# A change to a kernel

A Trainium2 kernel in raw Bass. Each change is traced through the code before it is run; then its result is given, and at the end why.

## The inputs

From the reference program:

~~~python
kernel_name = 'mk_sandwich_d1_jaxref_r8_e9c993'
~~~

The reference program's inputs, by name, type and shape:

~~~text
L0_attn_x: float32 [16, 512, 128]
L0_attn_wq_lat: float32 [128, 32]
L0_attn_wk_lat: float32 [128, 32]
L0_attn_wv_lat: float32 [128, 32]
L0_attn_wq_heads: float32 [32, 128]
L0_attn_wk_heads: float32 [32, 128]
L0_attn_wv_heads: float32 [32, 128]
L0_attn_w_proj: float32 [128, 128]
L0_attn_b_proj: float32 [128]
L0_ffn_Ws1: float32 [128, 512]
L0_ffn_bs1: float32 [512]
L0_ffn_Ws2: float32 [256, 128]
L0_ffn_bs2: float32 [128]
L0_ffn_We1: float32 [12, 128, 768]
L0_ffn_be1: float32 [12, 768]
L0_ffn_We2: float32 [12, 384, 128]
L0_ffn_be2: float32 [12, 128]
L0_ffn_Wr: float32 [128, 12]
L0_ffn_br: float32 [12]
~~~

## The kernel

This version passes the check below. Parts that the changes do not touch are left out, as marked.

~~~python
from contextlib import ExitStack
import concourse.bass as bass
from concourse import mybir
ALU = mybir.AluOpType
ACT = mybir.ActivationFunctionType
AX = mybir.AxisListType.X
F32 = mybir.dt.float32
BF16 = mybir.dt.bfloat16
I32 = mybir.dt.int32
P = 128
B, T, C = 16, 512, 128
NT = T // P
TILES = B * NT
LAT, HEADS, HD = 32, 16, 8
QUADS = B * HEADS // 4
# ... lines 16 to 19 left out
RT = 2 * P
# ... lines 21 to 23 left out
ROW = C + 2
# ... lines 25 to 32 left out
ROOM = B * T + RT
EXTRA = ROUTED - 2 * B * T // RT
BLANKS = (EXTRA + E) * RT // P
CHUNKS = HR // P
H_BANKS = 4
# ... lines 38 to 42 left out
def wait_apart(engine, sem, value, passed):
    engine.wait_ge(sem, value)
    engine.sem_inc(passed, 1)
def ge(engine, sem, value):
    if not (isinstance(value, int) and value <= 0):
        engine.wait_ge(sem, value)
# ... lines 49 to 60 stand in the diff
def projects(gs):
    return 0 <= gs and gs // 4 + EARLY < B
def present(kind, gs):
    if kind == "gap":
        return False
    if kind == "project":
        return projects(gs)
    return 0 <= gs + AHEAD[kind] < QUADS
def pair_at(gs, kind, n):
    return 2 * ((sum(len(items(k)) for k in range(FIRST, gs)) + items(gs).index((kind, n))) % RING)
# ... lines 71 to 76 stand in the diff
    dve.wait_ge(sem, done)
    dve.tensor_scalar(v, var, EPS, None, ALU.add).then_inc(sem, 1)
    dve.wait_ge(sem, done + 1)
    dve.tensor_scalar(half.bitcast(I32), v.bitcast(I32), 1, None, ALU.arith_shift_right).then_inc(sem, 1)
    dve.wait_ge(sem, done + 2)
    dve.tensor_scalar(y.bitcast(I32), half.bitcast(I32), -1.0, float(0x5F3759DF), ALU.mult, ALU.add).then_inc(sem, 1)
def newton(pool, passed, sem, done, y, v, t):
    for _ in range(NEWTON):
        pool.tensor_tensor(t, y, y, ALU.mult).then_inc(sem, 1)
        pool.wait_ge(sem, done + 1)
        pool.tensor_tensor(t, t, v, ALU.mult).then_inc(sem, 1)
        wait_apart(pool, sem, done + 2, passed)
        pool.tensor_scalar(t, t, -0.5, 1.5, ALU.mult, ALU.add).then_inc(sem, 1)
        pool.wait_ge(sem, done + 3)
        pool.tensor_tensor(y, y, t, ALU.mult).then_inc(sem, 1)
        done = done + 4
        pool.wait_ge(sem, done)
def rows_of(vector, n):
    return vector.rearrange("(o n) -> o n", o=1).broadcast_to([P, n])
def build(nc, a, out):
    with ExitStack() as ctx:
        def sb(name, shape, dt=F32):
            return ctx.enter_context(nc.sbuf_tensor(name, shape, dt))
        def sem(name):
            return ctx.enter_context(nc.semaphore(name))
        x_sb = sb("x_sb", [P, TILES, C])
        v_all = sb("v_all", [P, TILES, C])
        y_sb = sb("y_sb", [P, TILES, C])
        ident = sb("ident", [P, P])
        ident_bf = sb("ident_bf", [P, P], BF16)
        mask_q = sb("mask_q", [P, P], BF16)
        ysum = kept_xT = y_sb
        late = v_all[:, TILES - 7:TILES, :].rearrange("p t c -> p (t c)")
# ... lines 110 to 114 left out
        xn = row_area[:, 0:2 * NT * C].rearrange("p (a t c) -> p a t c", a=2, c=C)
# ... lines 116 to 124 left out
        def area(n, count=1):
            return pT_area[:, 1024 * n:1024 * (n + count)]
        blank = pT_area[:, 0:BLANKS * ROW].rearrange("p (r c) -> p r c", c=ROW)
        early = pT_area[:, BLANKS * ROW:]
        st = early[:, 0:6 * TILES].rearrange("p (t k) -> p t k", k=6)
# ... lines 130 to 135 stand in the diff
        v_flat = v_all[:].rearrange("p t c -> p (t c)")
        ycur = v_flat[:, 0:1024].rearrange("p (a t c) -> p a t c", a=2, c=C)
        yT = v_flat[:, 1024:2048].rearrange("p (a t) -> p a t", a=2)
        xn2 = v_flat[:, 2048:3072].rearrange("p (a t c) -> p a t c", a=2, c=C)
        gel = v_flat[:, 3072:4096].rearrange("p (a t) -> p a t", a=2)
        hid = v_flat[:, 4096:6144].rearrange("p (a j t) -> p a j t", a=2, j=2)
        R = 2 * NT
# ... lines 143 to 193 left out
        before = sb("before", [P, P])
# ... lines 195 to 197 left out
        st2 = sb("st2", [P, 2, 2 * NT, 6])
# ... lines 199 to 209 left out
        pad_row = kept[0:1, 2 * ROUTED + 2 * E:2 * ROUTED + 3 * E].bitcast(I32)
        place_cur = sb("place_cur", [P, 4, 2], I32)
        weight_cur = sb("weight_cur", [P, 4, 2])
# ... lines 213 to 220 stand in the diff
        rstd3 = area(9)[:, 15 * R:18 * R].rearrange("p (a t) -> p a t", a=3)
        shift = area(9)[:, 18 * R:21 * R].rearrange("p (a t) -> p a t", a=3)
        rden = sb("rden", [P, 2, NT, 4])
        ps = ctx.enter_context(nc.psum_tensor("ps", [P, 8, 512], F32))
        qk_dram = nc.dram_tensor("qk_dram", [2, B * HEADS, QK_ROWS, T], BF16).ap()
        beT_dram = nc.dram_tensor("beT_dram", [E, P, 7], F32).ap()
        b2_dram = nc.dram_tensor("b2_dram", [3, 2, C], BF16).ap()
        xn2_dram = nc.dram_tensor("xn2_dram", [B * T, C], F32).ap()
        xs_dram = nc.dram_tensor("xs_dram", [E * ROOM + BLANKS * P, ROW], F32).ap()
        ys_dram = nc.dram_tensor("ys_dram", [(2 * TILES + BLANKS) * P, C], F32).ap()
        X_LOADS = ((0, 2), (2, 4), (4, 8), (8, 16))
        s_x = [sem(f"x_loaded{n}") for n in range(len(X_LOADS))]; s_w = sem("w_loaded")
        s_const = sem("const_ready"); s_pstep = sem("pool_step")
        s_latT = sem("latT_done"); s_latT_sb = sem("latT_copied"); s_wmul = sem("w_multiplied"); s_wsb = sem("w_ready")
        s_stats = sem("ln_stats"); s_aggr = sem("ln_moments"); s_root1 = sem("ln_root_steps"); s_xn = sem("xn_ready")
        s_xT = sem("xT_done"); s_xT_sb = sem("xnT_ready"); s_vp = sem("v_projected"); s_vsb = sem("v_ready")
        s_qkp0 = sem("first_qk_projected"); s_first = [[sem(f"first_part{n}_ready{b}") for n in range(3)] for b in range(EARLY)]
        s_r0 = sem("first_rest_ready"); s_first_st = [sem(f"first_parts_stored{b}") for b in range(EARLY)]
        s_qkp = sem("qk_projected"); s_p1 = sem("part1_ready"); s_split = sem("split_steps"); s_parts = [sem(f"parts{n}_stored") for n in range(3)]
        s_qkset = sem("qk_cleared")
        s_ident = sem("ident_ready")
# ... lines 242 to 245 left out
        s_st = sem("scoresT_filled"); s_exp = sem("exp_done"); s_masked = sem("probs_masked"); s_pv = sem("pv_done"); s_outT = sem("outT_ready")
        s_rden = sem("rden_ready"); s_vcur = sem("v_cur_ready")
        s_passed = sem("waits_passed")
# ... lines 249 to 260 left out
        s_tagged = sem("rows_tagged"); s_idx = sem("slots_staged"); s_scat = [sem(f"rows_scattered{n}") for n in range(2)]
        s_cset = sem("counts_cleared"); s_table = sem("table_step"); s_tsum = sem("table_sums"); s_pad = sem("rows_padded")
        s_xs = [sem(f"xs_loaded{n}") for n in range(4)]
# ... lines 264 to 271 stand in the diff
        def skewed(engine, step):
            for n in range(10):
                step(n, n)
            with engine.Fori(5, B // 2 - 1) as it:
# ... lines 276 to 289 left out
        def expert_steps(engine, step):
            for n in range(8):
                step(n, n)
            with engine.Fori(1, (ROUTED - 4) // 8) as it:
                for k in range(8):
                    step(8 + k, 8 * it + k)
# ... lines 296 to 305 stand in the diff
            engine.dma_start(x_sb[:, NT * first:NT * last, :],
                             a["L0_attn_x"][first:last].rearrange("b (t p) c -> p (b t) c", p=P)).then_inc(s_x[n], 16)
        def pad(engine, experts):
            engine.wait_ge(s_table, TABLE_STEPS)
            engine.wait_ge(s_zero, 16)
            for e in experts:
                row = engine.value_load(pad_row[0:1, e:e + 1], min_val=0, max_val=E * ROOM - RT)
                at = E * ROOM + (EXTRA + e) * RT
                engine.dma_start(xs_dram[bass.ds(row, RT)], xs_dram[at:at + RT]).then_inc(s_pad, 16)
        block = ctx.enter_context(nc.Block())
        @block.sync
        def _(sp):
# ... lines 318 to 365 left out
            def step(gs, g):
# ... lines 367 to 378 left out
                if present("max_rows", gs):
                    slot = (gs + 1) % 4
                    sp.wait_ge(s_mT, g + 2)
                    for rg in range(2):
                        sp.dma_start(qk[ROWS * rg + M_ROWS.start:ROWS * rg + M_ROWS.stop, slot, 0].rearrange("p r (q t) -> p (r q) t", t=P),
                                     mT_sb[24 * rg:24 * rg + 24, (gs + 1) % 2, :]).then_inc(s_m[slot], 16)
                q = gs % 4
                if q and projects(gs):
                    heads_at = 4 * (g - q) + EARLY * HEADS
                    if q == 1:
                        wait_apart(sp, s_p1, g - q + 2, s_passed)
                        store_late(heads_at, 0, 0)
                    elif q == 2:
                        wait_apart(sp, s_split, 3 * (g - q) + 4, s_passed)
                        store_late(heads_at, 0, 1)
                        wait_apart(sp, s_p1, g - q + 4, s_passed)
                        store_late(heads_at, 1, 0)
                    else:
                        wait_apart(sp, s_split, 3 * (g - q) + 6, s_passed)
                        store_late(heads_at, 0, 2)
                elif q == 0 and projects(gs - 4):
                    wait_apart(sp, s_split, 3 * g, s_passed)
                    store_late(4 * g + (EARLY - 1) * HEADS, 1, 1)
# ... lines 402 to 408 stand in the diff
            for e in range(E):
                sp.dma_start(we1[:, e * 2 * HR:(e + 1) * 2 * HR], a["L0_ffn_We1"][e]).then_inc(s_we, 16)
            sp.wait_ge(s_beTsb, 1)
# ... lines 412 to 414 left out
            def move_rows(ns, n):
# ... lines 416 to 419 left out
                if 0 <= ns - 6 < B:
                    par, b = (ns - 6) % 2, n - 6
                    wait_apart(sp, s_store[par], 8 * (b - par) + 16, s_passed)
                    if ns - 8 >= 0:
                        wait_apart(sp, s_scat[par], 8 * R * (b - par), s_passed)
# ... lines 425 to 430 left out
            def load_rows(ring, j, row):
                e = sp.value_load(etile[0:1, bass.ds(j, 1)], min_val=0, max_val=E - 1)
                sp.dma_start(xs[:, ring % 4], xs_dram[bass.ds(row, RT), :].rearrange("(h p) c -> p h c", p=P)).then_inc(s_xs[ring % 4], 16)
                sp.dma_start(be_cur[:, ring], beT_dram[bass.ds(e, 1)].rearrange("e p k -> p (e k)")).then_inc(s_xs[ring % 4], 16)
            firsts = [find_rows(j) for j in range(3)]
            sp.wait_ge(s_pad, 16 * E)
            for par in range(2):
                sp.wait_ge(s_scat[par], 8 * R * B)
# ... lines 439 to 441 left out
            def expert_tile(ns, n):
                if ns + 3 < ROUTED:
                    row = find_rows(n + 3)
                    if ns > 0:
                        wait_apart(sp, s_xsT, n, s_passed)
                        wait_apart(sp, s_tag, 2 * n, s_passed)
                    load_rows((ns + 3) % 8, n + 3, row)
            expert_steps(sp, expert_tile)
# ... lines 450 to 464 stand in the diff
            for par in range(2):
                sp.wait_ge(s_out[par], 16 * PAIRS // 2)
        @block.gpsimd
        def _(pool):
            n = 0
            def chain(ins):
                nonlocal n
# ... lines 472 to 474 left out
            chain(pool.memset(ident[:], 0.0))
            pool.affine_select(out=ident[:], in_=ident[:], compare_op=ALU.not_equal, fill=1.0, base=0,
# ... lines 477 to 483 stand in the diff
            pool.memset(all_bf[:], 1.0)
            pool.memset(before[:], 1.0)
            pool.memset(ones[:], 1.0)
            pool.memset(ones_bf[:], 1.0)
            pool.iota(iota_i[:, 0:ROUTED], pattern=[[1, ROUTED]], base=0, channel_multiplier=0)
            pool.iota(iota_i[:, ROUTED:], pattern=[[1, E]], base=-int(FAR), channel_multiplier=0)
# ... lines 490 to 493 left out
            chain(pool.affine_select(out=before[:], in_=before[:], compare_op=ALU.is_gt, fill=0.0, base=0,
                                     pattern=[[1, P]], channel_multiplier=-1))
            pool.tensor_copy(iota_f[:], iota_i[:])
            pool.affine_select(out=mask_q[:], in_=mask_q[:], compare_op=ALU.is_ge, fill=MASKED, base=0,
# ... lines 498 to 519 stand in the diff
            def split_maxima(gs, g):
                buf, done = gs % 2, 4 * (g + 2)
                part_at = [m_part[:, buf, :, k, :] for k in range(3)]
                neg, left = (t[:, buf].rearrange("p (r x) -> p r x", r=2) for t in (m_neg, m_rest))
                ge(pool, s_tm, g + 1)
                wait_apart(pool, s_neg, g + 3, s_passed)
                pool.tensor_copy(part_at[0], neg).then_inc(s_msplit, 1)
                wait_apart(pool, s_msplit, done + 1, s_passed)
                pool.tensor_tensor(left, neg, part_at[0], ALU.subtract).then_inc(s_msplit, 1)
                wait_apart(pool, s_msplit, done + 2, s_passed)
                pool.tensor_copy(part_at[1], left).then_inc(s_msplit, 1)
                wait_apart(pool, s_msplit, done + 3, s_passed)
                pool.tensor_tensor(part_at[2], left, part_at[1], ALU.subtract).then_inc(s_msplit, 1)
            def split_rows(gs, g, k):
# ... lines 534 to 536 left out
                first = g - q
# ... lines 538 to 541 left out
                if what == 0:
                    pool.wait_ge(s_p1, first + 2 * s + 2)
                    ge(pool, s_split, done)
                    ins = pool.tensor_tensor(left, left, part[:, 0, s, 0, :], ALU.subtract)
# ... lines 546 to 552 left out
                else:
# ... lines 554 to 556 left out
                    ins = pool.tensor_tensor(part[:, 0, s, 2, :], left, part[:, 0, s, 1, :], ALU.subtract)
                ins.then_inc(s_split, 2)
            def step(gs, g):
                for n in range(UNITS):
                    if n == UNITS - 1 and present("max", gs):
                        split_maxima(gs, g)
                    if 0 <= gs < QUADS:
                        wait_apart(pool, s_exp, UNITS * g + n + 1, s_passed)
# ... lines 565 to 571 left out
                            masked = mask(unit.rearrange("p (i t) -> p i t", i=4)[:, :, 0:P], 4)
                        masked.then_inc(s_masked, 1)
                    if n in (1, 2) and projects(gs):
# ... lines 575 to 581 stand in the diff
                    src = v_all[:, first:first + 4, 32 * q:32 * q + 32]
                else:
                    src = v_all[:, bass.ds(g + 1 - q, 4), 32 * q:32 * q + 32]
                pool.tensor_copy(v_cur[:, q, :, :, 0:HD], src.rearrange("p t (h d) -> p t h d", d=HD)).then_inc(s_vcur, 1)
            pool.wait_ge(s_vsb, B)
            quad_steps(pool, step)
            def scatter(ns, n):
                if 0 <= ns - 7 < B:
# ... lines 590 to 592 left out
                    wait_apart(pool, s_idx, n - 6, s_passed)
                    for t in range(NT):
                        for k in range(2):
                            at = bass.IndirectOffsetOnAxis(ap=idx_cur[:, par, k, t:t + 1], axis=0)
                            pool.indirect_dma_start(xs_dram, at, rows_cur[k][:, par, t, :], None).then_inc(s_scat[par], 16)
            skewed(pool, scatter)
            def expert_tile(ns, n):
                if ns < ROUTED:
                    pool.wait_ge(s_xs[ns % 4], 32 * (n // 4 + 1) if isinstance(n, int) else 8 * (n - ns % 4) + 32)
                    if ns >= 4:
                        wait_apart(pool, s_yst[ns % 2], 16 * (n - ns % 2) - 32, s_passed)
                    pool.tensor_copy(place_cur[:, ns % 4], xs[:, ns % 4, :, C]).then_inc(s_tag, 1)
                    pool.tensor_copy(weight_cur[:, ns % 4], xs[:, ns % 4, :, C + 1]).then_inc(s_tag, 1)
                if 0 <= ns - 2:
                    pool.wait_ge(s_tag, 2 * n - 2)
                    wait_apart(pool, s_yesb, n - 1, s_passed)
                    for h in range(2):
# ... lines 610 to 624 stand in the diff
                load_x(act, n)
            act.wait_ge(s_latT, 1)
            act.activation(latT[:], ps[0:LAT, 0, 0:3 * P].rearrange("p (n c) -> p n c", n=3), ACT.Copy).then_inc(s_latT_sb, 1)
            act.wait_ge(s_wmul, 1)
            act.activation(w_qkv[:, 0, :], ps[:, 1, 0:C], ACT.Copy, scale=float(HD) ** -0.5)
            act.activation(w_qkv[:, 1:3, :], ps[:, 1, C:3 * C].rearrange("p (n c) -> p n c", n=2), ACT.Copy).then_inc(s_wsb, 1)
            def keep_xT(b):
                act.wait_ge(s_xT, b + 1)
                act.activation(y_flat[:, T * b:T * b + T], ps[:, b % 2, :], ACT.Copy).then_inc(s_xT_sb, 1)
            def keep_v(b):
                act.wait_ge(s_vp, b + 1)
                act.activation(v_all[:, NT * b:NT * b + NT, :], ps[:, 6 + b % 2, :].rearrange("p (t c) -> p t c", c=C),
# ... lines 637 to 639 left out
                    act.wait_ge(s_qkp0, 2 * b + s + 1)
                    act.activation(part[:, b, s, 0, :], ps[:, 2 + 2 * b + s, :], ACT.Copy).then_inc(s_first[b][0], 1)
            def second_parts(b):
# ... lines 643 to 658 stand in the diff
            def copy_rows(gs, g, s):
                first = g - gs % 4
                bank = pair_at(gs, "project", s)
                act.wait_ge(s_qkp, first + 2 * s + 2)
                if gs >= 4:
                    act.wait_ge(s_split, 3 * first - 6 * (1 - s))
                    act.wait_ge(s_parts[0], PARTS[0] // 4 * first)
                else:
                    act.wait_ge(s_first_st[0], sum(PARTS))
                act.activation(rest[:, 0, s, :], ps[:, bank, :], ACT.Copy)
                act.activation(part[:, 0, s, 0, :], ps[:, bank, :], ACT.Copy).then_inc(s_p1, 2)
            def step(gs, g):
                for n in range(UNITS):
                    if 0 <= gs < QUADS:
# ... lines 673 to 685 stand in the diff
                        act.wait_ge(s_tm, g + 2)
                        if gs - 1 >= 0:
                            slot = (gs - 1) % 4
                            act.wait_ge(s_m[slot], 8 * (g - 1 - slot) + 32)
                        act.activation(mT_sb[:, (gs + 1) % 2, :], ps[0:48, pair_at(gs, "max_rows", 0), 0:64].bitcast(BF16),
# ... lines 691 to 696 left out
            act.wait_ge(s_yq, QUADS)
            act.wait_ge(s_vcur, QUADS)
# ... lines 699 to 701 left out
            def shared(ns, n):
# ... lines 703 to 736 left out
                if 0 <= ns - 2 < B:
# ... lines 738 to 743 left out
                    for t in range(NT):
                        last = act.activation(xn2[:, par, t, :], x4[:, t, :], ACT.Identity,
                                              scale=rstd2[:, ns % 2, NT + t:NT + t + 1], bias=shift2[:, ns % 2, t:t + 1])
# ... lines 747 to 760 left out
            def expert_tile(ns, n):
                if ns < ROUTED:
                    for k in range(CHUNKS):
                        act.wait_ge(s_he, CHUNKS * n + k + 1)
                        ring = (CHUNKS * ns + k) % H_BANKS
                        act.activation(gelE[:, ring, :], ps[:, ring, 0:RT], ACT.Gelu,
                                       bias=be_cur[:, ns % 8, 3 + k:4 + k]).then_inc(s_ge, 1)
# ... lines 768 to 771 left out
                if 0 <= ns - 1 < ROUTED:
                    act.wait_ge(s_yeT, n)
                    act.activation(ysT[:, (ns - 1) % 2, :], ps[:, YT_BANK, 0:RT], ACT.Identity,
                                   bias=be_cur[:, (ns - 1) % 8, 6:7]).then_inc(s_yeTsb, 1)
# ... lines 776 to 778 left out
            for n in range(PAIRS):
                par = n % 2
                act.wait_ge(s_shift, 2 * n + 2)
# ... lines 782 to 788 stand in the diff
        def _(pe):
            pe.wait_ge(s_ident, 1)
            pe.wait_ge(s_w, 6 * 16)
            for n in range(3):
                last = pe.transpose(ps[0:LAT, 0, n * P:(n + 1) * P], lat_in[:, n, :], ident[:])
            last.then_inc(s_latT, 1)
            pe.wait_ge(s_latT_sb, 1)
            for n in range(3):
                last = pe.matmul(ps[:, 1, n * C:(n + 1) * C], latT[:, n, :], heads_in[:, n, :], start=True, stop=True)
# ... lines 798 to 804 stand in the diff
                last.then_inc(s_xT, 1)
            def first_qk(b):
                pe.wait_ge(s_xT_sb, b + 1)
                for s in range(2):
                    pe.matmul(ps[:, 2 + 2 * b + s, :], w_qkv[:, s, :], y_flat[:, T * b:T * b + T], start=True, stop=True).then_inc(s_qkp0, 1)
            def project_v(b):
                pe.wait_ge(s_xT_sb, b + 1)
                ge(pe, s_vsb, b - 1)
                for t in range(NT):
                    at = T * b + t * P
# ... lines 815 to 830 left out
            def rows(i, part_of_q, lo, hi, slot, k):
                base = 64 * (i // 2)
                return qk[base:base + k, slot, part_of_q, i % 2, lo:hi]
            def wait_emptied(gs, g, at):
# ... lines 835 to 845 left out
                kind, u = items(gs - back)[n]
# ... lines 847 to 858 left out
            def project(gs, g, s, bank):
                at = g - gs % 4 + EARLY * NT
                xT = (y_sb[:, at:at + NT] if isinstance(at, int) else y_sb[:, bass.ds(at, NT), :]).rearrange("p t c -> p (t c)")
                pe.matmul(ps[:, bank, :], w_qkv[:, s, :], xT, start=True, stop=True).then_inc(s_qkp, 2)
            def scores_by_query(gs, g, u, bank):
                slot = (gs + 2) % 4
# ... lines 865 to 885 left out
            def scores_by_key(gs, g, n, bank):
                slot = gs % 4
                if n == 0:
                    pe.wait_ge(s_m[slot], 8 * (g - slot) + 32)
# ... lines 890 to 896 left out
            def turn_maxima(gs, g, bank):
                wait_apart(pe, s_msplit, 4 * (g + 2), s_passed)
                pe.transpose(ps[0:48, bank, 0:64].bitcast(BF16), m_part[:, (gs + 1) % 2].rearrange("p r n x -> p (r n x)"),
                             ident_bf[:]).then_inc(s_tm, 1)
            def turn_back(gs, g, bank):
                pe.wait_ge(s_outT, g - 1)
                for qt in range(NT):
# ... lines 904 to 924 stand in the diff
                        bank = pair_at(gs, kind, n)
                        wait_emptied(gs, g, at)
                        if kind == "max":
                            scores_by_query(gs, g, n, bank)
                        elif kind == "exp":
                            scores_by_key(gs, g, n, bank)
                        elif kind == "max_rows":
                            turn_maxima(gs, g, bank)
                        elif kind == "project":
# ... lines 934 to 941 stand in the diff
            pe.wait_ge(s_outT, QUADS)
            pe.transpose(ps[:, 4, 0:7 * E], be_rows[:], ident[0:7 * E, 0:7 * E]).then_inc(s_beT, 1)
            def bias(bank, n):
                row = bias_rows[:, n].rearrange("k (o c) -> k o c", o=1).broadcast_to([3, NT, C])
                pe.matmul(ps[:, bank, :], ones_bf[:], row, start=True, stop=False)
# ... lines 947 to 1025 left out
            def expert_tile(ns, n):
                if ns < ROUTED:
# ... lines 1028 to 1030 left out
                    for k in range(CHUNKS):
                        ring = (CHUNKS * ns + k) % H_BANKS
# ... lines 1033 to 1047 left out
                if 0 <= ns - 2 < ROUTED:
                    pe.wait_ge(s_yeTsb, n - 1)
                    ge(pe, s_yesb, n - 2)
                    for h in range(2):
                        last = pe.transpose(ps[:, Y_BANK, h * P:(h + 1) * P], ysT[:, ns % 2, h * P:(h + 1) * P], ident[:])
# ... lines 1053 to 1072 stand in the diff
                dve.wait_ge(s_aggr, k + 1)
                tiles = slice(tiles.start, tiles.stop)
                y, (v, half, t) = rstd1[:, tiles], (root1[:, i, tiles] for i in range(3))
                def then(ins):
                    nonlocal roots
                    roots += 1
                    ins.then_inc(s_root1, 1)
                    dve.wait_ge(s_root1, roots)
                then(dve.tensor_scalar(v, mv1[:, tiles, 1], EPS, None, ALU.add))
                then(dve.tensor_scalar(half.bitcast(I32), v.bitcast(I32), 1, None, ALU.arith_shift_right))
                then(dve.tensor_scalar(y.bitcast(I32), half.bitcast(I32), -1.0, float(0x5F3759DF), ALU.mult, ALU.add))
                for _ in range(NEWTON):
# ... lines 1085 to 1090 stand in the diff
                    dve.tensor_tensor(rest[:, b, s, :], ps[:, 2 + 2 * b + s, :], part[:, b, s, 0, :], ALU.subtract).then_inc(s_r0, 1)
            def third_parts(b):
# ... lines 1093 to 1106 stand in the diff
            dve.tensor_tensor(be_rest[:], be_in[:], be_part[:, 0, :], ALU.subtract).then_inc(s_be, 1)
            dve.wait_ge(s_be, 2)
            dve.tensor_copy(be_part[:, 1, :], be_rest[:]).then_inc(s_be, 1)
            dve.wait_ge(s_be, 3)
            dve.tensor_tensor(be_part[:, 2, :], be_rest[:], be_part[:, 1, :], ALU.subtract).then_inc(s_be, 1)
            def take_maxima(gs, g, u):
                buf, bank = gs % 2, pair_at(gs, "max", u)
                grid = maxima[:, buf]
                to = (grid[:, :, 0, 0:16:5], grid[:, :, 1, 0:16:5], grid[:, :, 0, 11:15], grid[:, :, 1, 11:15], grid[:, :, :, 6:8])[u]
                dve.wait_ge(s_mx, UNITS * (g + 2) + u + 1)
                if u == 0:
                    ge(dve, s_neg, g + 1)
                dve.tensor_reduce(to, ps[:, bank:bank + 2, :].rearrange("p a (j k) -> p a j k", k=P), AX, ALU.max).then_inc(s_mxf, 1)
            def join_maxima(gs, g):
                buf = gs % 2
                ge(dve, s_msplit, 4 * (g + 1))
                dve.wait_ge(s_mxf, UNITS * (g + 3))
# ... lines 1124 to 1148 left out
            def pick_step(ns, n, i):
# ... lines 1150 to 1156 left out
                elif i in (1, 7):
                    ins = dve.tensor_tensor(lowest, source, wide(top[:, k, :]), ALU.is_equal)
                elif i in (2, 8):
                    ins = dve.tensor_tensor(lowest, lowest, numbers, ALU.mult)
                elif i in (3, 9):
                    ins = dve.tensor_reduce(top[:, 2, :], lowest, AX, ALU.min)
                elif i in (4, 10):
                    ins = dve.tensor_tensor(onehot[:, k], numbers, wide(top[:, 2, :]), ALU.is_equal)
                elif i == 5:
                    ins = dve.scalar_tensor_tensor(out=masked, in0=onehot[:, 0], scalar=-HUGE, in1=logit, op0=ALU.mult, op1=ALU.add)
                elif i == 11:
                    ins = dve.tensor_tensor(by_expert(both), onehot[:, 0], onehot[:, 1], ALU.add)
                else:
                    ins = dve.tensor_tensor(top[:, 2, :], top[:, 1, :], top[:, 0, :], ALU.subtract)
                ins.then_inc(s_rt, 1)
            def place_step(ns, n, i):
                done = ROUTE_STEPS // 2 * (n - 6) + PICK_STEPS + i
                dve.wait_ge(s_rt, done)
                if i == 0:
                    dve.wait_ge(s_pref, n - 4)
                    base = rooms[:].rearrange("p (o e) -> p o e", o=1).broadcast_to([P, R, E])
                    ins = dve.tensor_tensor(place, by_expert(ps[:, 7, NT * E:NT * E + R * E]), base, ALU.add)
                elif i in (1, 2):
                    ins = dve.tensor_tensor(chosen[:, i - 1], onehot[:, i - 1], place, ALU.mult)
# ... lines 1181 to 1186 left out
                elif i == 5:
                    ins = dve.tensor_tensor(counted, counted, newly, ALU.add)
# ... lines 1189 to 1195 left out
                else:
                    ins = dve.tensor_tensor(pair_w[:, 1, :], top[:, 3, :], pair_w[:, 0, :], ALU.mult)
                ins.then_inc(s_rt, 1)
            def root_step(n, par, cols, i):
# ... lines 1200 to 1208 left out
                elif i % 3 == 0:
                    ins = dve.tensor_tensor(t, y, y, ALU.mult)
                elif i % 3 == 1:
                    ins = dve.scalar_tensor_tensor(out=t, in0=t, scalar=-0.5, in1=v, op0=ALU.mult, op1=ALU.mult)
                else:
                    ins = dve.scalar_tensor_tensor(out=y, in0=t, scalar=1.5, in1=y, op0=ALU.add, op1=ALU.mult)
# ... lines 1215 to 1223 left out
            def tile_table():
                def then(ins):
                    nonlocal table_done
                    table_done += 1
                    ins.then_inc(s_table, 1)
                    dve.wait_ge(s_table, table_done)
# ... lines 1230 to 1248 left out
            def shared(ns, n):
                par = ns % 2
                first, second, third = (0 <= ns - k < B for k in (1, 2, 3))
# ... lines 1252 to 1293 left out
                if first:
                    at = moved[:, 4 * n - 4:4 * n] if isinstance(n, int) else moved[:, bass.ds(4 * n - 4, 4)]
# ... lines 1296 to 1310 left out
            def expert_tile(ns, n):
                if ns < ROUTED:
                    par = ns % 2
                    for k in range(CHUNKS):
                        ring = (CHUNKS * ns + k) % H_BANKS
# ... lines 1316 to 1318 left out
                        dve.scalar_tensor_tensor(out=hidT[:, par, k, :], in0=ps[:, ring, RT:2 * RT], scalar=be_cur[:, ns % 8, k:k + 1],
                                                 in1=gelE[:, ring, :], op0=ALU.add, op1=ALU.mult).then_inc(s_hide, 1)
# ... lines 1321 to 1323 left out
                if 0 <= ns - 2:
                    par = ns % 2
                    dve.wait_ge(s_ye, n - 1)
                    dve.wait_ge(s_tag, 2 * n - 2)
                    if ns >= 4:
                        dve.wait_ge(s_yst[par], 16 * (n - par) - 32)
                    dve.tensor_tensor(ys[:, par], ps[:, Y_BANK, 0:RT].rearrange("p (h c) -> p h c", h=2),
                                      weight_cur[:, (ns - 2) % 4].rearrange("p (h o) -> p h o", o=1).broadcast_to([P, 2, C]),
                                      ALU.mult).then_inc(s_yesb, 1)
            dve.wait_ge(s_we, 16 * 2 * E)
            for par in range(2):
                dve.wait_ge(s_scat[par], 8 * R * B)
            expert_steps(dve, expert_tile)
            for n in range(PAIRS + 2):
                if n < PAIRS:
# ... lines 1339 to 1348 stand in the diff
                        last = dve.bn_aggr(mv3[:, ring, t, :], st2[:, par, t, :])
                    last.then_inc(s_seedC, 1)
                    seed(dve, s_seedC, SEED_OPS * n + 1, rstd3[:, ring], root3[:, ring, 0], root3[:, ring, 1], mv3[:, ring, :, 1])
                if n >= 2:
                    dve.wait_ge(s_normal, n - 1)
                    dve.tensor_tensor(final[:, n % 2], final[:, n % 2], pair_of(x_sb, n - 2), ALU.add).then_inc(s_fin, 1)
                if 1 <= n <= PAIRS:
                    ring = (n - 1) % 3
                    dve.wait_ge(s_newtC, NEWTON_OPS * n)
                    dve.scalar_tensor_tensor(out=shift[:, ring], in0=mv3[:, ring, :, 0], scalar=-1.0, in1=rstd3[:, ring], op0=ALU.mult,
                                             op1=ALU.mult).then_inc(s_shift, 1)
                    dve.wait_ge(s_shift, 2 * n - 1)
                    dve.tensor_tensor(shift[:, ring], shift[:, ring], pair_of(moved, n - 1), ALU.add).then_inc(s_shift, 1)
# ... lines 1362 to 1378 left out
~~~

## The check

Each version is built for the chip and then run in the instruction-level simulator with its race detector on. The run must end, and the outputs must be finite and agree with the reference within bounds. A version can fail by a data race, a semaphore race, a deadlock, NaN or inf, wrong values, a read of memory that it has not written, or a refusal by the build. The simulator fills memory that was never written with NaN and refuses most reads of bytes that still belong to an earlier tile.

## Change 1, to the kernel above

~~~diff
--- before.py
+++ after.py
@@ -49,12 +49,14 @@
 FIRST, LAST = -2, QUADS + 1
 UNITS = 5
 RING = 3
-ITEMS = (("max", 0), ("exp", 0), ("max", 1), ("exp", 1), ("max_rows", 0), ("turn_back", 0),
+ITEMS = (("max", 0), ("exp", 0), ("max", 1), ("exp", 1), ("turn_back", 0), ("max_rows", 0),
          ("max", 2), ("exp", 2), ("max", 3), ("exp", 3), ("max", 4), ("exp", 4))
 AHEAD = {"max": 2, "exp": 0, "max_rows": 1, "turn_back": -2}
 EXTRA_ITEMS = {0: (("project", 0),), 1: (("project", 1),), 2: (("gap", 0),)}
 DIAGONALS = (0, 2, 1, 3)
 PV_BANKS = (6, 7)
+PRODUCTS = {("exp", 0): (2, 3), ("exp", 2): (1, 0), ("exp", 3): (1, 1), ("exp", 4): (1, 2)}
+LAST_READ = (0, 3, 0, 3, 2)
 EARLY = 2
 def items(gs):
     return ITEMS + EXTRA_ITEMS.get(gs % 4, ())
@@ -71,6 +73,7 @@
 ROOT_STEPS = 13
 NEWTON = 3
 ROOT_OPS = 3 + 3 * NEWTON
+ROOT1_OPS = ROOT_OPS + 1
 NEWTON_OPS = 4 * NEWTON
 SEED_OPS = 4
 def seed(dve, sem, done, y, v, half, var):
@@ -130,6 +133,7 @@
         mv1 = early[:, 6 * TILES:8 * TILES].rearrange("p (t k) -> p t k", k=2)
         rstd1 = early[:, 8 * TILES:9 * TILES]
         root1 = early[:, 9 * TILES:12 * TILES].rearrange("p (k t) -> p k t", k=3)
+        shift1 = early[:, 17 * TILES:18 * TILES]
         iota_i = early[:, 12 * TILES:12 * TILES + ROUTED + E].bitcast(I32)
         tag_i = early[:, 12 * TILES + ROUTED + E:12 * TILES + ROUTED + E + BLANKS + 2 * TILES + E].bitcast(I32)
         pT = pT_area[:, :].rearrange("p (a n t) -> p a n t", a=2, n=5)
@@ -213,8 +217,7 @@
         tag = sb("tag", [P, 2 * TILES])
         tags = tag[:, :].rearrange("p (k t) -> p k t", k=2)
         idx_cur = sb("idx_cur", [P, 2, 2, NT], I32)
-        picked = area(0, 4).rearrange("p (a k t c) -> p a k t c", a=2, k=2, c=C)
-        summed = area(4, 3).rearrange("p (a t c) -> p a t c", a=3, c=C)
+        picked = area(0, 6).rearrange("p (a t k c) -> p a t k c", a=3, k=2, c=C)
         final = area(7, 2).rearrange("p (a t c) -> p a t c", a=2, c=C)
         root3 = area(9)[:, 0:9 * R].rearrange("p (a k t) -> p a k t", a=3, k=3)
         mv3 = area(9)[:, 9 * R:15 * R].rearrange("p (a t k) -> p a t k", a=3, k=2)
@@ -264,8 +267,8 @@
         s_xsT = sem("xsT_done"); s_xsTsb = sem("xsT_ready"); s_he = sem("expert_h_done"); s_ge = sem("expert_gelu_ready")
         s_hide = sem("expert_hidden_ready"); s_w1c = sem("w1_cur_ready"); s_w2c = sem("w2_cur_ready"); s_yeT = sem("expert_yT_done"); s_yeTsb = sem("expert_yT_ready")
         s_ye = sem("expert_y_done"); s_yesb = sem("expert_y_ready"); s_yst = [sem(f"ys_stored{n}") for n in range(2)]
-        s_tag = sem("tags_read"); s_sum = sem("routed_sums"); s_shift = sem("shift_ready"); s_normal = sem("normalised"); s_pick = [sem(f"rows_picked{n}") for n in range(2)]
-        s_comb = sem("combine_steps"); s_st3 = sem("stats3"); s_seedC = sem("seedC"); s_newtC = sem("newtonC"); s_fin = sem("final_steps")
+        s_tag = sem("tags_read"); s_sum = sem("routed_sums"); s_shift = sem("shift_ready"); s_normal = sem("normalised"); s_pick = [sem(f"rows_picked{n}") for n in range(3)]
+        s_st3 = sem("stats3"); s_seedC = sem("seedC"); s_newtC = sem("newtonC"); s_fin = sem("final_steps")
         s_out = [sem(f"out_stored{n}") for n in range(2)]
         STEPS = B + 8
         TABLE_AT = B + 5
@@ -296,10 +299,17 @@
             for n in range(ROUTED - 4, ROUTED + 2):
                 step(n, n)
         PAIRS = B // 2
+        def summed(n, t):
+            return ps[:, 2 * (n % 4) + t // NT, t % NT * C:(t % NT + 1) * C]
         def pair_of(t, n):
             return t[:, R * n:R * n + R]
         def tiles4(t, b):
             return t[:, 4 * b:4 * b + 4, :] if isinstance(b, int) else t[:, bass.ds(4 * b, 4), :]
+        GROUPS = tuple(last for _, last in X_LOADS)
+        def rows_of_batch_ready(engine, b):
+            engine.wait_ge(s_root1, ROOT1_OPS * (1 + sum(b >= last for last in GROUPS)))
+            if b >= 2:
+                engine.wait_ge(s_xT, b - 1)
         y_flat = y_sb[:].rearrange("p t c -> p (t c)")
         def load_x(engine, n):
             first, last = X_LOADS[n]
@@ -402,7 +412,7 @@
                     store_late(4 * g + (EARLY - 1) * HEADS, 1, 2)
             quad_steps(sp, step)
             sp.wait_ge(s_st, 5 * QUADS)
-            sp.wait_ge(s_pv, QUADS)
+            sp.wait_ge(s_pv, NT * QUADS)
             for e in range(E):
                 sp.dma_start(we2[:, e * HR:(e + 1) * HR].rearrange("p (k d) -> p k d", k=3),
                              a["L0_ffn_We2"][e].rearrange("(k p) d -> p k d", p=P)).then_inc(s_we, 16)
@@ -450,15 +460,16 @@
             for par in range(2):
                 sp.wait_ge(s_yst[par], 32 * ROUTED // 2)
             def pick(n):
-                for k in range(2):
-                    at = (k * TILES + R * n) * P
-                    sp.dma_start(picked[:, n % 2, k], ys_dram[at:at + R * P].rearrange("(t p) c -> p t c", p=P)).then_inc(s_pick[n % 2], 16)
-            for n in range(2):
+                for h in range(2):
+                    at = 2 * (R * n + NT * h) * P
+                    sp.dma_start(picked[:, n % 3, NT * h:NT * h + NT].rearrange("p t k c -> p t (k c)"),
+                                 ys_dram[at:at + 2 * NT * P].rearrange("(t p k) c -> p t (k c)", p=P, k=2)).then_inc(s_pick[n % 3], 16)
+            for n in range(3):
                 pick(n)
             for n in range(PAIRS + 2):
-                if n + 2 < PAIRS:
-                    sp.wait_ge(s_comb, n + 1)
-                    pick(n + 2)
+                if n + 3 < PAIRS:
+                    sp.wait_ge(s_sum, n + 1)
+                    pick(n + 3)
                 if n >= 2:
                     sp.wait_ge(s_fin, n - 1)
                     sp.dma_start(out[2 * n - 4:2 * n - 2].rearrange("b (t p) c -> p (b t) c", p=P), final[:, n % 2]).then_inc(s_out[n % 2], 16)
@@ -477,7 +488,7 @@
                                pattern=[[-1, P]], channel_multiplier=1).then_inc(s_ident, 1)
             pool.memset(v_cur[:], 0.0)
             pool.iota(tag_i[:, 0:BLANKS], pattern=[[P, BLANKS]], base=2 * TILES * P, channel_multiplier=1)
-            pool.iota(tag_i[:, BLANKS:BLANKS + 2 * TILES], pattern=[[TILES * P, 2], [P, TILES]], base=0, channel_multiplier=1)
+            pool.iota(tag_i[:, BLANKS:BLANKS + 2 * TILES], pattern=[[1, 2], [2 * P, TILES]], base=0, channel_multiplier=2)
             chain(pool.iota(tag_i[:, BLANKS + 2 * TILES:], pattern=[[ROOM, E]], base=0, channel_multiplier=0))
             pool.tensor_copy(tag[:], tag_i[:, BLANKS:BLANKS + 2 * TILES])
             pool.tensor_copy(rooms[:], tag_i[:, BLANKS + 2 * TILES:])
@@ -498,22 +509,8 @@
                                pattern=[[-1, P]], channel_multiplier=1)
             pool.tensor_copy(before_bf[:], before[:])
             pool.tensor_copy(ident_bf[:], ident[:]).then_inc(s_const, 1)
-            groups = (2, 4, 8, 16)
-            def normal_rows(b):
-                pool.wait_ge(s_root1, ROOT_OPS * (1 + sum(b >= last for last in groups)))
-                if b >= 2:
-                    pool.wait_ge(s_xT, b - 1)
-                for t in range(NT):
-                    at = NT * b + t
-                    last = pool.tensor_scalar(xn[:, b % 2, t, :], x_sb[:, at, :], mv1[:, at, 0:1], rstd1[:, at:at + 1],
-                                              ALU.subtract, ALU.mult)
-                last.then_inc(s_xn, 1)
-            for b in range(4):
-                normal_rows(b)
             chain(pool.memset(blank, 0.0))
             pool.tensor_copy(blank[:, :, PLACE], tag_i[:, 0:BLANKS].rearrange("p (r o) -> p r o", o=1)).then_inc(s_zset, 1)
-            for b in range(4, B):
-                normal_rows(b)
             def mask(blocks, count):
                 return pool.affine_select(out=blocks, in_=blocks, compare_op=ALU.is_ge, fill=0.0, base=0,
                                           pattern=[[0, count], [1, P]], channel_multiplier=-1)
@@ -575,7 +572,7 @@
                         split_rows(gs, g, n - 1)
                 if not 0 <= gs + 1 < QUADS:
                     return
-                ge(pool, s_pv, g - 2)
+                ge(pool, s_pv, NT * (g - 2))
                 q = (gs + 1) % 4
                 if isinstance(g, int):
                     first = 4 * ((g + 1) // 4)
@@ -610,15 +607,10 @@
                         at = bass.IndirectOffsetOnAxis(ap=place_cur[:, (ns - 2) % 4, h:h + 1], axis=0)
                         pool.indirect_dma_start(ys_dram, at, ys[:, ns % 2, h, :], None).then_inc(s_yst[ns % 2], 16)
             expert_steps(pool, expert_tile)
-            for n in range(PAIRS + 1):
-                if n < PAIRS:
-                    par = n % 2
-                    pool.wait_ge(s_pick[par], 32 * (n // 2 + 1))
-                    pool.tensor_tensor(picked[:, par, 0], picked[:, par, 0], picked[:, par, 1], ALU.add).then_inc(s_sum, 1)
-                if n >= 1:
-                    ring = (n - 1) % 3
-                    pool.wait_ge(s_seedC, SEED_OPS * n)
-                    newton(pool, s_passed, s_newtC, NEWTON_OPS * (n - 1), rstd3[:, ring, :], root3[:, ring, 0, :], root3[:, ring, 2, :])
+            for n in range(PAIRS):
+                ring = n % 3
+                pool.wait_ge(s_seedC, SEED_OPS * (n + 1))
+                newton(pool, s_passed, s_newtC, NEWTON_OPS * n, rstd3[:, ring, :], root3[:, ring, 0, :], root3[:, ring, 2, :])
         @block.scalar
         def _(act):
             for n in (0, 1):
@@ -643,16 +635,29 @@
                 for s in range(2):
                     act.wait_ge(s_r0, 2 * b + s + 1)
                     act.activation(part[:, b, s, 1, :], rest[:, b, s, :], ACT.Copy).then_inc(s_first[b][1], 1)
+            def normal_rows(b):
+                rows_of_batch_ready(act, b)
+                for t in range(NT // 2, NT):
+                    at = NT * b + t
+                    last = act.activation(xn[:, b % 2, t, :], x_sb[:, at, :], ACT.Identity, scale=rstd1[:, at:at + 1],
+                                          bias=shift1[:, at:at + 1])
+                last.then_inc(s_xn, 1)
+            normal_rows(0)
+            normal_rows(1)
             keep_xT(0)
             first_parts(0)
+            normal_rows(2)
             keep_xT(1)
             second_parts(0)
             keep_v(0)
             first_parts(1)
+            normal_rows(3)
             keep_xT(2)
             second_parts(1)
             keep_v(1)
             for b in range(3, B):
+                if b + 1 < B:
+                    normal_rows(b + 1)
                 keep_xT(b)
                 keep_v(b - 1)
             keep_v(B - 1)
@@ -673,13 +678,13 @@
                         act.wait_ge(s_st, UNITS * g + n + 1)
                         if gs == 0 and n == 0:
                             act.wait_ge(s_zero, 16)
-                        if n == 0:
-                            ge(act, s_pv, g - 1)
+                        if gs >= 2:
+                            act.wait_ge(s_pv, NT * (g - 2) + LAST_READ[n] + 1)
                         bank = pair_at(gs, "exp", n)
                         act.activation(pT[:, gs % 2, n, :], ps[:, bank:bank + 2, :].rearrange("p a b -> p (a b)"),
                                        ACT.Exp).then_inc(s_exp, 1)
                     if n == 0 and 0 <= gs - 2 < QUADS:
-                        act.wait_ge(s_pv, g - 1)
+                        act.wait_ge(s_pv, NT * (g - 1))
                         ge(act, s_tb, g - 3)
                         act.activation(outT[:, gs % 2, :], ps[:, PV_BANKS[gs % 2], :], ACT.Copy).then_inc(s_outT, 1)
                     if n == 1 and present("max_rows", gs):
@@ -782,7 +787,7 @@
                 if n >= 2:
                     act.wait_ge(s_out[par], 16 * (n // 2))
                 for t in range(R):
-                    last = act.activation(final[:, par, t, :], summed[:, n % 3, t, :], ACT.Identity,
+                    last = act.activation(final[:, par, t, :], summed(n, t), ACT.Identity,
                                           scale=rstd3[:, n % 3, t:t + 1], bias=shift[:, n % 3, t:t + 1])
                 last.then_inc(s_normal, 1)
         @block.tensor
@@ -798,7 +803,7 @@
             last.then_inc(s_wmul, 1)
             pe.wait_ge(s_wsb, 1)
             def turn_xn(b):
-                pe.wait_ge(s_xn, b + 1)
+                pe.wait_ge(s_xn, 2 * (b + 1))
                 ge(pe, s_xT_sb, b - 1)
                 for t in range(NT):
                     last = pe.transpose(ps[:, b % 2, t * P:(t + 1) * P], xn[:, b % 2, t, :], ident[:])
@@ -904,21 +909,20 @@
                     last = pe.transpose(ps[:, bank, qt * P:(qt + 1) * P], outT[:, gs % 2, qt * P:(qt + 1) * P], ident[:])
                 last.then_inc(s_tb, 1)
             def products(gs, g, kb):
-                buf, slot = (gs - 1) % 2, (gs - 1) % 4
+                buf, slot = gs % 2, gs % 4
                 bank = PV_BANKS[buf]
                 if kb == 0:
-                    pe.wait_ge(s_vcur, g)
-                    ge(pe, s_outT, g - 2)
+                    pe.wait_ge(s_vcur, g + 1)
+                    ge(pe, s_outT, g - 1)
                 if kb < 3:
-                    pe.wait_ge(s_masked, UNITS * g - 2 + kb)
+                    pe.wait_ge(s_masked, UNITS * g + 3 + kb)
                 for i in range(4):
                     rg, head = divmod(i, 2)
                     n, at = ((2 * head, 0), (2 * head + 1, 0), (4, 256 * head), (2 * head + 1, 384))[kb]
                     w = T - kb * P
                     last = pe.matmul(ps[32 * i:32 * i + 32, bank, kb * P:T], v_cur[:, slot, kb, i, :],
                                      pT[:, buf, n, 512 * rg + at:512 * rg + at + w], start=(kb == 0), stop=(kb == 3))
-                if kb == 3:
-                    last.then_inc(s_pv, 1)
+                last.then_inc(s_pv, 1)
             def step(gs, g):
                 for at, (kind, n) in enumerate(items(gs)):
                     if present(kind, gs):
@@ -934,8 +938,10 @@
                             project(gs, g, n, bank)
                         else:
                             turn_back(gs, g, bank)
-                    if kind == "exp" and n < 4 and 0 <= gs - 1 < QUADS:
-                        products(gs, g, n)
+                    if (kind, n) in PRODUCTS:
+                        late, kb = PRODUCTS[kind, n]
+                        if 0 <= gs - late < QUADS:
+                            products(gs - late, g - late, kb)
             quad_steps(pe, step)
             pe.wait_ge(s_w2, 176)
             pe.wait_ge(s_yq, QUADS)
@@ -1053,20 +1059,35 @@
                     last.then_inc(s_ye, 1)
             turn_rows(0, 0)
             expert_steps(pe, expert_tile)
+            for n in range(PAIRS):
+                pe.wait_ge(s_pick[n % 3], 32 * (n // 3 + 1))
+                ge(pe, s_normal, n - 3)
+                for h in range(2):
+                    bank = 2 * (n % 4) + h
+                    tiles = slice(NT * h, NT * h + NT)
+                    for k in range(2):
+                        pe.matmul(ps[:, bank, :], ident[:], picked[:, n % 3, tiles, k, :], start=(k == 0), stop=False)
+                    shared_y = pair_of(ysum, n)[:, tiles, :]
+                    last = pe.matmul(ps[:, bank, :], ident[:], shared_y, start=False, stop=True)
+                last.then_inc(s_sum, 1)
         @block.vector
         def _(dve):
             for side in range(2):
                 last = dve.memset(qk[:, :, side], float(side))
             last.then_inc(s_qkset, 1)
             roots = 0
+            stats = 0
+            def statistics(k, first, last_b):
+                nonlocal stats
+                dve.wait_ge(s_x[k], 16)
+                for t in range(NT * first, NT * last_b):
+                    last = dve.bn_stats(st[:, t, :], x_sb[:, t, :])
+                last.then_inc(s_stats, 1)
+                stats += 1
             def moments(k):
                 nonlocal roots
                 tiles = range(NT * X_LOADS[k][0], NT * X_LOADS[k][1])
-                dve.wait_ge(s_x[k], 16)
-                for t in tiles:
-                    last = dve.bn_stats(st[:, t, :], x_sb[:, t, :])
-                last.then_inc(s_stats, 1)
-                dve.wait_ge(s_stats, k + 1)
+                dve.wait_ge(s_stats, stats)
                 for t in tiles:
                     last = dve.bn_aggr(mv1[:, t, :], st[:, t, :])
                 last.then_inc(s_aggr, 1)
@@ -1085,6 +1106,14 @@
                     then(dve.tensor_tensor(t, y, y, ALU.mult))
                     then(dve.scalar_tensor_tensor(out=t, in0=t, scalar=-0.5, in1=v, op0=ALU.mult, op1=ALU.mult))
                     then(dve.scalar_tensor_tensor(out=y, in0=t, scalar=1.5, in1=y, op0=ALU.add, op1=ALU.mult))
+                then(dve.scalar_tensor_tensor(out=shift1[:, tiles], in0=mv1[:, tiles, 0], scalar=-1.0, in1=y, op0=ALU.mult, op1=ALU.mult))
+            def normal_rows(b):
+                rows_of_batch_ready(dve, b)
+                for t in range(NT // 2):
+                    at = NT * b + t
+                    last = dve.tensor_scalar(xn[:, b % 2, t, :], x_sb[:, at, :], mv1[:, at, 0:1], rstd1[:, at:at + 1],
+                                             ALU.subtract, ALU.mult)
+                last.then_inc(s_xn, 1)
             def first_rests(b):
                 for s in range(2):
                     dve.wait_ge(s_first[b][0], s + 1)
@@ -1093,14 +1122,27 @@
                 for s in range(2):
                     dve.wait_ge(s_first[b][1], s + 1)
                     dve.tensor_tensor(part[:, b, s, 2, :], rest[:, b, s, :], part[:, b, s, 1, :], ALU.subtract).then_inc(s_first[b][2], 1)
+            statistics(0, 0, 2)
             moments(0)
+            normal_rows(0)
+            normal_rows(1)
+            statistics(1, 2, 4)
             moments(1)
             first_rests(0)
+            normal_rows(2)
             third_parts(0)
+            statistics(2, 4, 6)
+            first_rests(1)
+            normal_rows(3)
+            third_parts(1)
+            statistics(2, 6, 8)
             moments(2)
-            first_rests(1)
-            third_parts(1)
+            for b in range(4, 8):
+                normal_rows(b)
+                statistics(3, 2 * b, 2 * b + 2)
             moments(3)
+            for b in range(8, B):
+                normal_rows(b)
             dve.wait_ge(s_w2, 160)
             dve.tensor_copy(be_part[:, 0, :], be_in[:]).then_inc(s_be, 1)
             dve.wait_ge(s_be, 1)
@@ -1339,10 +1381,8 @@
                     par, ring = n % 2, n % 3
                     dve.wait_ge(s_sum, n + 1)
                     ge(dve, s_normal, n - 2)
-                    dve.tensor_tensor(summed[:, ring], picked[:, par, 0], pair_of(ysum, n), ALU.add).then_inc(s_comb, 1)
-                    dve.wait_ge(s_comb, n + 1)
                     for t in range(R):
-                        last = dve.bn_stats(st2[:, par, t, :], summed[:, ring, t, :])
+                        last = dve.bn_stats(st2[:, par, t, :], summed(n, t))
                     last.then_inc(s_st3, 1)
                     dve.wait_ge(s_st3, n + 1)
                     for t in range(R):
~~~

### Trace

1. The hunks, in order.
- ITEMS swaps `turn_back` and `max_rows`; `PRODUCTS` and `LAST_READ` are new.
- `ROOT1_OPS` and `shift1` (early, 17 to 18 TILES) are new.
- `picked` becomes a ring of 3 holding both k side by side. `summed` moves to PSUM banks `2*(n%4)+h`. `s_comb` goes and `s_pick` has three entries.
- `rows_of_batch_ready` is new.
- SP: `s_pv` counts by NT; `pick` reads interleaved rows.
- Pool: tags become `2*row + k`; `normal_rows` goes; the picked add goes.
- Act: half of `normal_rows` (tiles 2, 3), per-unit waits on `s_pv`, `summed` from PSUM.
- PE: `turn_xn` waits `2 * (b + 1)`; `products` is rescheduled and every kb increments `s_pv`; a final identity-matmul sum increments `s_sum`.
- DVE: `statistics` is split from `moments`, one more root op, the other half of `normal_rows` (tiles 0, 1), bn_stats from PSUM.

2. ITEMS and products. For quad g, PE issues kb 0, 1, 2 in step g+1 after exp 2, 3, 4, and kb 3 in step g+2 after exp 0. The `s_pv` values are 4g+1 to 4g+4, in PE order. For g=0: kb 0 to 2 in step 1, kb 3 in step 2. The last: step QUADS+1, which is LAST, gives kb 3 of QUADS-1, so the total is 4*QUADS, matching `sp.wait_ge(s_pv, NT * QUADS)`. The masked wait `UNITS * g + 3 + kb` equals the old `UNITS * (g+1) - 2 + kb`.

3. Does Act overwrite pT too early? kb 0 reads n 0, 2; kb 1 reads n 1, 3; kb 2 reads n 4; kb 3 reads n 1, 3. The last reads are (0,3,0,3,2), equal to `LAST_READ`. Unit n of quad gs reuses the buffer of gs-2 and waits `NT * (g - 2) + LAST_READ[n] + 1`, so the read is covered.

4. Could that deadlock? At step gs=2, Act's exp 0 needs `s_pv` 1, issued in step 1. The outT copy then needs 4*(2-1)=4, which is kb 3 of quad 0, issued right after exp 0 of step 2. PE does not need later Act work to reach it. Unit 1 needs 4 as well. `turn_back` comes after that product and waits `s_outT` g-1=1, given by that copy. It now precedes `max_rows`, as Act serves outT at n=0 and mT at n=1, so the order agrees. `wait_emptied` is mostly left out and is not judged.

5. v_cur: the Pool writes slot (g+1)%4, last used by quad g-3, whose end is 4*(g-2), exactly `ge(pool, s_pv, NT * (g - 2))`. The PV bank: quad g reuses the bank of g-2, whose copy is outT number g-1, the value awaited.

6. `shift1`: TILES=64, so it lies at early columns 1088 to 1152. iota_i starts at 768, and tag_i ends at 768 + ROUTED + 2E + BLANKS + 128. ROUTED and E are in left-out lines. The printed `range(ROUTED - 4, ROUTED + 2)` with Fori in eights fits ROUTED at 76, leaving the end at 1044. No overlap is shown. It is written as the last root op, counted by `ROOT1_OPS` = 13 per group.

7. Readiness: batches 0 and 1 wait 13, batches 2 and 3 wait 26, 4 to 7 wait 39, 8 to 15 wait 52. `GROUPS` is (2,4,8,16), so the sums agree. The ACT and DVE reads of mv1, rstd1 and shift1 follow those increments.

8. Now `s_xn`. Previously one engine, the Pool, gave one increment per batch. Now both `normal_rows` functions end `last.then_inc(s_xn, 1)`, one on Act for tiles 2 and 3, one on DVE for tiles 0 and 1. PE waits `pe.wait_ge(s_xn, 2 * (b + 1))`. Can two increments of the same engine meet the wait for b=0?

9. Act issues `normal_rows(0)` and `normal_rows(1)` back to back. Each waits only `s_root1 >= 13`, as the `s_xT` wait starts at b >= 2. DVE, too, runs `normal_rows(0)`, `normal_rows(1)` back to back after `moments(0)`. Neither engine waits on the other's `s_xn`. Possible increments before PE's first wait: Act0, Act1, DVE0, DVE1. The value 2 is reached by Act0+DVE0, by Act0+Act1, or by DVE0+DVE1.

10. In the DVE0+DVE1 order, PE passes the wait while Act has not written `xn[:, 0, 2:4]`, and the transposes of t=2, 3 read bytes that nothing orders. This order is plausible: the Trainium skill's VectorE page gives a higher rate for fp32 single-source ops with SBUF operands, and its ScalarE page puts an ACTIVATE with both scale and bias as pointer operands at about 372 ns plus 0.833 ns per element.

11. Does a line further on close it? For b=1 the wait is 4. `normal_rows(2)` on each engine waits `s_xT >= 1`, i.e. turn_xn(0), so lookahead is limited to one batch, but one batch is enough to be ambiguous at every b: at b the value 2b+2 can be made of an engine's b and b+1 increments, without the other's b. Nothing printed between the engines orders Act's b+1 after DVE's b, or the reverse. The suspicion stands.

12. Tail. The `picked` ring: pick n+3 waits `s_sum` n+1, after PE has read slot n%3. Size: 3*8*2*128 = 6144 = six areas. The bank pair n%4 is rewritten after `s_normal` n-3, i.e. Act's read of pair n-4; Act's read comes after `s_shift`, after the bn_stats of that pair. Each group opens with `start=(k == 0)` in its own bank. `s_sum` is PE only.

13. Tags: value 2*(P*t + p) + k, blanks from 2*TILES*P up; `pick` splits `(t p k)` the same way. Statistics: `s_stats` is DVE only and `moments` waits the running count, so every earlier bn_stats is done.

14. Forecast: the product schedule, the pT waits and the final PSUM sum close. The shared count `s_xn` does not: a wait on 2*(b+1) can be met by either engine's two increments, from the first batch. The detector should report this as a semaphore race at `s_xn`; the unordered read of `xn` by the transposes is its consequence, and would be a data race if reported instead. No build refusal or hang is seen ahead of it.

Verdict before the run: it fails with a semaphore race (chance of passing: 8 in 100).

### Result

The version failed with a semaphore race.

~~~text
SemaphoreRace: PE (I-5347) waits for semaphore $114 xn_ready >= 2, which can be met by Activation (I-3300) (incremented it to 1), Activation (I-3303) (incremented it to 2) and also by DVE (I-8697) (incremented it to 3), DVE (I-8700) (incremented it to 4): on hardware the wait may pass after either.
~~~

## Trying a fix

Steps 8 to 11 already found this. In the message, `xn_ready >= 2` is the PE wait of `turn_xn(0)`; Activation I-3300 and I-3303 are one engine's pair, DVE I-8697 and I-8700 the other's. Each half needs its own count, both awaited by PE.

~~~diff
--- before.py
+++ after.py
@@ -241,5 +241,5 @@
         s_r0 = sem("first_rest_ready"); s_first_st = [sem(f"first_parts_stored{b}") for b in range(EARLY)]
         s_qkp = sem("qk_projected"); s_p1 = sem("part1_ready"); s_split = sem("split_steps"); s_parts = [sem(f"parts{n}_stored") for n in range(3)]
-        s_qkset = sem("qk_cleared")
+        s_qkset = sem("qk_cleared"); s_xn_dve = sem("xn_ready_dve")
         s_ident = sem("ident_ready")
         s_qk = [sem(f"qk_loaded{n}") for n in range(4)]
@@ -804,5 +804,6 @@
             pe.wait_ge(s_wsb, 1)
             def turn_xn(b):
-                pe.wait_ge(s_xn, 2 * (b + 1))
+                pe.wait_ge(s_xn, b + 1)
+                pe.wait_ge(s_xn_dve, b + 1)
                 ge(pe, s_xT_sb, b - 1)
                 for t in range(NT):
@@ -1114,5 +1115,5 @@
                     last = dve.tensor_scalar(xn[:, b % 2, t, :], x_sb[:, at, :], mv1[:, at, 0:1], rstd1[:, at:at + 1],
                                              ALU.subtract, ALU.mult)
-                last.then_inc(s_xn, 1)
+                last.then_inc(s_xn_dve, 1)
             def first_rests(b):
                 for s in range(2):
~~~

Each semaphore now has one incrementing engine, so a count of b + 1 means that this engine has finished its half of batch b, and PE needs both halves before transposing. The lookahead of one batch stays harmless, since `s_xT` still guards the reuse of `xn`. One more semaphore is taken, while `s_comb` was freed. The main risk is a later fault hidden by this one, in the rescheduled products or in `wait_emptied`, whose lines are mostly left out. Chance of passing: 77 in 100.

The patched version passed the check.

The run confirms that one semaphore per engine ends the ambiguity; the patched version was not run on a chip. The patch cures the fault, keeps the split of `normal_rows` and gives up no printed overlap, only one more semaphore. "`s_comb` was freed" gives no slack: the third `s_pick` already took that place, so the total is now one above the kernel before the change.

## Why change 1 failed

The rule, from the message, is that a wait must not be one that different increments can meet: short of its full total, a sum of equal increments from two unordered producers does not say which of them has arrived. Before the change the Pool alone incremented `s_xn`, once per batch, so a count of one engine's increments named the batches done.

A chip could be harmed too: PE's transposes could read a half of `xn` not yet written. The overview page of the Trainium skill calls unsynced concurrent access to the same memory a real hazard. No run printed here shows a wrong value.

The trace in hindsight. The forecast before the run was right; steps 8 and 9 decided it. Step 11 is false in "ambiguous at every b" and in "Nothing printed between the engines orders Act's b+1 after DVE's b, or the reverse". At b=15 the wait is 32, and each engine gives 16, so all are needed. At b=1, DVE's batch 2 follows `first_rests(0)`, which waits for Act's `first_parts(0)`, issued after Act's batch 1; Act's batch 2 waits `s_root1` 26, reached by `moments(1)`, after DVE's batch 1. b=3 is closed in the same way: DVE's batch 4 follows `third_parts(1)`, which waits for Act's `second_parts(1)`, issued after Act's batch 3, and Act's batch 4 waits `s_root1` 39, reached by `moments(2)`, after DVE's batch 3. The message names b=0, where no such order exists. Step 6 guessed ROUTED at 76, and step 4 left `wait_emptied` unjudged, its lines left out; the patched version keeps both.

To carry over. When one producer's work is split between two engines, check whether a wait on the shared count could be met by one engine running a batch ahead; if so, give each engine its own semaphore and wait, or order the increment of the batch ahead after the wait, or after the increments that the wait counts.
